# A change to a kernel

A Trainium2 kernel in Tile for eight cores. Each change is traced through the code before it is run; then its result is given, and at the end why.

## The inputs

From the reference program:

~~~python
kernel_name = 'mk_adaln_d1_jaxref_r4_297c4b'
~~~

The reference program's inputs, by name, type and shape, before any split over the cores:

~~~text
L0_attn_hidden_states: bfloat16 [2, 2048, 256]
L0_attn_ln_gamma: bfloat16 [256]
L0_attn_ln_beta: bfloat16 [256]
L0_attn_W_qkv: bfloat16 [768, 256]
L0_attn_b_qkv: bfloat16 [768]
L0_attn_W_out: bfloat16 [256, 256]
L0_attn_b_out: bfloat16 [256]
L0_ffn_gate_w: bfloat16 [8, 256]
L0_ffn_gate_b: bfloat16 [8]
L0_ffn_w1: bfloat16 [8, 256, 256]
L0_ffn_b1: bfloat16 [8, 256]
L0_ffn_w2: bfloat16 [8, 256, 256]
L0_ffn_b2: bfloat16 [8, 256]
L0_ffn_w3: bfloat16 [8, 256, 256]
L0_ffn_b3: bfloat16 [8, 256]
L0_c: bfloat16 [2, 256]
L0_wmod: bfloat16 [256, 1536]
~~~

## The kernel

This version passes the check below.

~~~python
import numpy as np
import concourse.bass as bass
import concourse.tile as tile
from concourse import mybir
from concourse.libnrt import (
    PhysicalAddress,
    get_dma_mask_from_physical,
    logical_to_physical_core_id,
)
from concourse.masks import make_identity
F32 = mybir.dt.float32
BF = mybir.dt.bfloat16
U32 = mybir.dt.uint32
ALU = mybir.AluOpType
ACTF = mybir.ActivationFunctionType
ET = mybir.EngineType
EPS = 1e-5
VW = 17
SLOT = 1024 + 4 * 16 * VW
BLOCKS = [(0, 0, 128), (1, 0, 128), (2, 0, 128), (3, 0, 64), (3, 64, 64)]
TORD = (0, 2, 1, 3)
RATE = 0.58
def input_shard_spec():
    return {
        "L0_attn_hidden_states": ("core_a", ("core_b", "hbm"), None),
        "L0_c": ("core_a", None),
    }
def _phys(arm, r):
    chip = arm.logical - arm.logical % 8
    return logical_to_physical_core_id(chip + r, arm.node_id_4, trn_type="TRN2")
def _engines(mask, n, taken=0):
    mine = [e for e in range(16) if (mask & ~taken) >> e & 1][:n]
    assert len(mine) == n
    return sum(1 << e for e in mine)
def kernel(tc, ins, outs):
    nc = tc.nc
    V, S, P, T = nc.vector, nc.scalar, nc.gpsimd, nc.tensor
    g = lambda n: ins["L0_" + n]
    x_d, c_d, wmod_d = g("attn_hidden_states"), g("c"), g("wmod")
    out_d = outs[0]
    nb = len(BLOCKS)
    with (
        tc.sbuf_pool(name="sb", bufs=1) as sb,
        tc.sbuf_pool(name="wk", bufs=2) as wk,
        tc.psum_pool(name="ps", bufs=1) as ps,
    ):
        rot = [6, 7]
        def bank(k, shape, dt=F32, name="bk"):
            return ps.tile(shape, dt, offset=2048 * k, name=name)
        def otile(shape, dt=F32):
            rot.append(rot.pop(0))
            return bank(rot[-1], shape, dt, "o")
        res = sb.tile([128, 4, 256], BF, name="res")
        gbuf = sb.tile([128, 4, 8, 256], BF, name="gbuf")
        cc = sb.tile([128, 2], BF, name="cc")
        nc.scalar.dma_start(out=cc[:], in_=c_d[0].rearrange("(c p) -> p c", p=128))
        xt = sb.tile([128, 4, 256], BF, name="xt")
        xv = x_d[0].rearrange("(t p) f -> p t f", p=128)
        nc.sync.dma_start(out=xt[:, 0:2], in_=xv[:, 0:2])
        wm = sb.tile([128, 2, 512], BF, name="wm")
        wm2 = sb.tile([128, 2, 1024], BF, name="wm2")
        wmv = wmod_d[:, :].rearrange("(c p) n -> p c n", p=128)
        nc.sync.dma_start(out=wm[:], in_=wmv[:, :, 0:512])
        nc.sync.dma_start(out=xt[:, 2:4], in_=xv[:, 2:4])
        wqkv = sb.tile([128, 6, 256], BF, name="wqkv")
        nc.sync.dma_start(out=wqkv[:], in_=g("attn_W_qkv")[:, :].rearrange("(n p) f -> p n f", p=128))
        pcol = sb.tile([128, 10], BF, name="pcol")
        nc.sync.dma_start(out=pcol[:, 0:2], in_=g("attn_ln_gamma")[:].rearrange("(c p) -> p c", p=128))
        nc.sync.dma_start(out=pcol[:, 2:4], in_=g("attn_ln_beta")[:].rearrange("(c p) -> p c", p=128))
        nc.sync.dma_start(out=pcol[:, 4:10], in_=g("attn_b_qkv")[:].rearrange("(c p) -> p c", p=128))
        tab = np.zeros((128, 14), np.float32)
        par = (np.arange(128) // 16) % 2
        tab[:, 0] = 0.25 * (par == 0)
        tab[:, 1] = 0.25 * (par == 1)
        tab[:, 2:10] = np.arange(8)
        for r in range(4):
            tab[32 * r : 32 * r + 32, 10 + r] = 1.0
        tab_d = nc.inline_tensor(tab)
        ct = sb.tile([128, 14], F32, name="ct")
        nc.sync.dma_start(ct[:], tab_d[:])
        nc.sync.dma_start(out=wm2[:], in_=wmv[:, :, 512:1536])
        wo = sb.tile([128, 2, 256], BF, name="wo")
        nc.sync.dma_start(out=wo[:], in_=g("attn_W_out")[:, :].rearrange("(n p) f -> p n f", p=128))
        rows = sb.tile([24, 256], BF, name="rows")
        nc.sync.dma_start(out=rows[0:8, :], in_=g("ffn_gate_w")[:, :])
        nc.sync.dma_start(out=rows[8:16, :], in_=g("ffn_b1")[:, :])
        nc.sync.dma_start(out=rows[16:24, :], in_=g("ffn_b2")[:, :])
        bo = sb.tile([128, 256], BF, name="bo")
        nc.sync.dma_start(out=bo[:], in_=g("attn_b_out")[:].partition_broadcast(128))
        gateb = sb.tile([128, 8], BF, name="gateb")
        nc.sync.dma_start(out=gateb[:], in_=g("ffn_gate_b")[:].partition_broadcast(128))
        brow = sb.tile([128, 2, 2, 128], BF, name="brow")
        nc.gpsimd.memset(brow[:], 0.0)
        for l, nm in enumerate(("ffn_b1", "ffn_b2")):
            for o in range(2):
                nc.sync.dma_start(out=brow[4 * o : 4 * o + 4, l],
                                  in_=g(nm)[:, o * 128 : o * 128 + 128].rearrange("(p j) f -> j p f", p=2))
        b3 = sb.tile([8, 256], BF, name="b3")
        nc.sync.dma_start(out=b3[:], in_=g("ffn_b3")[:, :])
        w1 = sb.tile([128, 8, 2, 256], BF, name="w1")
        w2 = sb.tile([128, 8, 2, 256], BF, name="w2")
        w3 = sb.tile([128, 8, 2, 256], BF, name="w3")
        order = tc.manual_schedule(engines={ET.PE, ET.Activation, ET.DVE, ET.Pool})
        order.__enter__()
        warm = sb.tile([128, 1], F32, name="warm")
        V.memset(warm[:], 0.0)
        S.activation(warm[:], warm[:], ACTF.Exp)
        nhalf = sb.tile([128, 4], F32, name="nhalf")
        V.memset(nhalf[:], -0.5)
        idb = sb.tile([128, 128], BF, name="idb")
        make_identity(nc, idb[:])
        kv0 = sb.tile([128, SLOT], BF, name="kv0")
        kvr = [sb.tile([128, SLOT], BF, name=f"kvr{d}") for d in range(3)]
        def vslot(t):
            return t[:, 1024:SLOT].rearrange("p (t h e) -> p t h e", t=4, h=16)
        P.memset(vslot(kv0)[:, :, :, 16:17], 1.0)
        idf = sb.tile([128, 128], F32, name="idf")
        make_identity(nc, idf[:])
        def rstd(dst, var, sl=slice(0, 128)):
            n = dst.shape[1]
            P.tensor_scalar(dst, var, EPS, None, op0=ALU.add)
            P.tensor_tensor(dst, dst, nhalf[sl, 0:n], op=ALU.pow)
        mv = sb.tile([128, 4, 2], F32, name="mv")
        rs = sb.tile([128, 4], F32, name="rs")
        def ln_stats(dst_mv, src):
            st = wk.tile([128, 6], F32, name="st", bufs=4)
            V.bn_stats(out=st[:], in_=src)
            V.bn_aggr(out=dst_mv, in_=st[:])
        for t in range(2):
            ln_stats(mv[:, t, :], xt[:, t, :])
        rstd(rs[:, 0:2], mv[:, 0:2, 1])
        nm1 = sb.tile([128, 1], F32, name="nm1")
        P.tensor_scalar(nm1[:], mv[:, 1, 0:1], rs[:, 1:2], -1.0, op0=ALU.mult, op1=ALU.mult)
        ex = sb.tile([128, 2], F32, name="ex")
        S.activation(ex[:], cc[:], ACTF.Exp, scale=-1.0)
        V.tensor_scalar(ex[:], ex[:], 1.0, None, op0=ALU.add)
        V.reciprocal(ex[:], ex[:])
        sbc = sb.tile([128, 2, 2, 128], BF, name="sbc")
        V.tensor_tensor(sbc[:, 0], ex[:].unsqueeze(2).to_broadcast([128, 2, 128]),
                        cc[:].unsqueeze(2).to_broadcast([128, 2, 128]), op=ALU.mult)
        shi = sbc[:, 0, :, 0]
        for t in range(2, 4):
            ln_stats(mv[:, t, :], xt[:, t, :])
        rstd(rs[:, 2:4], mv[:, 2:4, 1])
        colsa = sb.tile([128, 10], F32, name="colsa")
        V.tensor_copy(colsa[:], pcol[:])
        sa = sb.tile([128, 256], F32, name="sa")
        c1 = sb.tile([128, 256], F32, name="c1")
        pms = [bank(6, [128, 256], name="pm"), bank(7, [128, 256], name="pm")]
        for half in (1, 0):
            for k in range(2):
                T.matmul(pms[half][:], lhsT=sbc[:, 0, k, :], rhs=wm[:, k, half * 256 : half * 256 + 256], start=k == 0, stop=k == 1)
        n1 = sb.tile([128, 256], F32, name="n1")
        S.activation(n1[:], xt[:, 1, :], ACTF.Identity, bias=nm1[:], scale=rs[:, 1:2])
        V.tensor_scalar(c1[:], pms[1][:], 1.0, None, op0=ALU.add)
        S.copy(sa[:], pms[0][:])
        wT = sb.tile([128, 2, 768], BF, name="wT")
        wTr = sb.tile([128, 2, 512], BF, name="wTr")
        pw = [bank(c, [128, 768], BF, "pw") for c in range(2)]
        for c in range(2):
            for n in range(6):
                T.transpose(pw[c][:, n * 128 : n * 128 + 128], wqkv[:, n, c * 128 : c * 128 + 128], idb[:])
        for c in range(2):
            S.activation(wT[:, c, :], pw[c][:], ACTF.Copy, scale=colsa[:, c : c + 1])
        for c in range(2):
            S.copy(wTr[:, c, 0:256], pw[c][:, 0:256])
        h = sb.tile([128, 4, 256], F32, name="h")
        ys = sb.tile([128, 4, 256], BF, name="ys")
        xnT = sb.tile([128, 2, 4, 128], BF, name="xnT")
        qp = sb.tile([128, 2, 4, 2, 128], BF, name="qp")
        qz = [sb.tile([128, 4, 2, 2, 128], BF, name=f"qz{t}") for t in range(4)]
        bqc = sb.tile([128, 2], F32, name="bqc")
        mv2s, rs2s, nm2s = {}, {}, {}
        def stats(t):
            tmp = wk.tile([128, 256], F32, name="tmp")
            V.scalar_tensor_tensor(tmp[:], xt[:, t, :], mv[:, t, 0:1], c1[:], op0=ALU.subtract, op1=ALU.mult)
            V.scalar_tensor_tensor(h[:, t, :], tmp[:], rs[:, t : t + 1], sa[:], op0=ALU.mult, op1=ALU.add)
        def stats2(t):
            mv2s[t] = mv2 = wk.tile([128, 2], F32, name="mv2", bufs=4)
            rs2s[t] = rs2 = wk.tile([128, 1], F32, name="rs2", bufs=4)
            nm2s[t] = nm2 = wk.tile([128, 1], F32, name="nm2", bufs=4)
            ln_stats(mv2[:], h[:, t, :])
            V.tensor_scalar(rs2[:], mv2[:, 1:2], EPS, None, op0=ALU.add)
            P.tensor_tensor(rs2[:], rs2[:], nhalf[:, 0:1], op=ALU.pow)
            if t < 3:
                P.tensor_scalar(nm2[:], mv2[:, 0:1], rs2[:], -1.0, op0=ALU.mult, op1=ALU.mult)
        def norm2(t):
            if t < 3:
                S.activation(ys[:, t, :], h[:, t, :], ACTF.Identity, bias=nm2s[t][:], scale=rs2s[t][:])
            else:
                V.tensor_scalar(ys[:, t, :], h[:, t, :], mv2s[t][:, 0:1], rs2s[t][:], op0=ALU.subtract, op1=ALU.mult)
        turned = {}
        def turn(t):
            turned[t] = pt = bank(2 if t == 0 else 7, [128, 256], BF, "pt")
            for c in range(2):
                T.transpose(pt[:, c * 128 : c * 128 + 128], ys[:, t, c * 128 : c * 128 + 128], idb[:])
        def x_evac(t):
            V.tensor_copy(xnT[:, :, t, :], turned[t][:].rearrange("p (c q) -> p c q", c=2))
        def q_mm(t, pq):
            for n in range(2):
                for c in range(2):
                    T.matmul(pq[:, n * 128 : n * 128 + 128], lhsT=wT[:, c, n * 128 : n * 128 + 128],
                             rhs=xnT[:, c, t, :], start=c == 0, stop=c == 1)
        def q_evac(t, pq):
            for n in range(2):
                V.scalar_tensor_tensor(
                    qp[:, n, t], pq[:, n * 128 : n * 128 + 128].unsqueeze(1).to_broadcast([128, 2, 128]),
                    bqc[:, n : n + 1], ct[:, 0:2].unsqueeze(2).to_broadcast([128, 2, 128]),
                    op0=ALU.add, op1=ALU.mult)
        pkvs = {}
        def proj(t):
            if t == 0:
                pkvs["q"] = pq = bank(4, [128, 256], name="pq")
                q_mm(0, pq[:])
            if t == 0:
                pk, pv = bank(3, [128, 256], name="pk")[:], bank(5, [128, 256], name="pv")[:]
            else:
                pkv = bank((0, 5, 6, 6)[t], [128, 512], name="pkv")
                pk, pv = pkv[:, 0:256], pkv[:, 256:512]
            pkvs[t] = pk, pv
            for n in range(2):
                for c in range(2):
                    T.matmul(pk[:, n * 128 : n * 128 + 128], lhsT=wT[:, c, 256 + n * 128 : 384 + n * 128],
                             rhs=xnT[:, c, t, :], start=c == 0, stop=c == 1)
            for c in range(2):
                T.matmul(pv, lhsT=xnT[:, c, t, :], rhs=wT[:, c, 512:768], start=c == 0, stop=c == 1)
        def k_evac(t):
            (S.copy if t == 0 else V.tensor_copy)(kv0[:, 0:1024].rearrange("p (n q) -> p n q", n=2)[:, :, t * 128 : t * 128 + 128],
                          pkvs[t][0].rearrange("p (n q) -> p n q", n=2))
        def v_evac(t):
            (S.copy if t < 1 else V.tensor_copy)(
                vslot(kv0)[:, t, :, 0:16], pkvs[t][1].rearrange("p (h d) -> p h d", h=16))
        cctx = tc.collective(replica_groups=[list(range(8))], shared_outs=[k[:] for k in kvr] + [gbuf[:]], sems=3 + nb)
        cx = cctx.__enter__()
        def send():
            for arm in tc.SwitchCoreId([ET.Pool]):
                me = arm.logical % 8
                taken = 0
                for d in range(1, 4):
                    ph = _phys(arm, me ^ d)
                    m = _engines(get_dma_mask_from_physical(arm.pa.phys, ph), 5, taken)
                    taken |= m
                    pa = PhysicalAddress.from_phys(ph)
                    cx.remote_dma_fused([bass.RemoteDMATransfer(
                        dma_engine_mask=m, srcs=[kv0[:]],
                        dsts=[bass.Dst(kvr[d - 1][:], rid=pa.rid, pnc=pa.pnc, write_sem=cx.sems[d - 1].sem)])])
            for d in range(3):
                cx.wait_inc(cx.sems[d], 5, acquire=[kvr[d][:]])
        def slot(kt):
            return kv0[:] if kt < 4 else kvr[kt // 4 - 1][:]
        def kslot(n, kt):
            j = TORD[kt % 4]
            return slot(kt)[:, n * 512 + j * 128 : n * 512 + j * 128 + 128]
        cols = sb.tile([128, 2, 24], F32, name="cols")
        ga = sb.tile([128, 256], F32, name="ga")
        gb = sb.tile([128, 256], F32, name="gb")
        gbb = sb.tile([128, 256], BF, name="gbb")
        modc = sb.tile([128, 4], F32, name="modc")
        woT = sb.tile([128, 2, 256], BF, name="woT")
        boe = sb.tile([128, 256], F32, name="boe")
        base = sb.tile([128, 4, 256], F32, name="base")
        wtmp = sb.tile([128, 4, 2, 2, 32], BF, name="wtmp")
        ind = sb.tile([128, 8, 64], BF, name="ind")
        ones = sb.tile([128, 128], BF, name="ones")
        def setup():
            for w, nm in ((w1, "ffn_w1"), (w2, "ffn_w2"), (w3, "ffn_w3")):
                P.tensor_copy(w[0:1, 0, 0, 0:1], kvr[0][0:1, 0:1])
                nc.sync.dma_start(out=w[:], in_=g(nm)[:, :, :].rearrange("e (c p) o -> p e c o", p=128))
            sf = sb.tile([128, 2], F32, name="sf")
            V.tensor_tensor(sf[:], ex[:], cc[:], op=ALU.mult)
            V.tensor_tensor(sbc[:, 1], sf[:].unsqueeze(2).to_broadcast([128, 2, 128]), sbc[:, 0], op=ALU.subtract)
            for t in range(4):
                if t:
                    pq = otile([128, 256])
                    q_mm(t, pq[:])
                    q_evac(t, pq[:])
                    yield 0.8, -9
                for r in range(4):
                    V.tensor_scalar(qz[t][:, r], qp[:, :, t], ct[:, 10 + r : 11 + r], None, op0=ALU.mult)
                spread.add(t)
                yield 0.8, -9
            pm2 = otile([128, 2, 256])
            for i, off in enumerate((0, 768)):
                for k in range(4):
                    T.matmul(pm2[:, i], lhsT=sbc[:, k // 2, k % 2, :], rhs=wm2[:, k % 2, off : off + 256], start=k == 0, stop=k == 3)
            src = wk.tile([128, 2, 256], F32, name="gsrc")
            V.tensor_copy(src[:], pm2[:])
            sg = wk.tile([128, 2, 256], F32, name="sg")
            V.tensor_scalar(sg[:], src[:], 0.0, 2.0, op0=ALU.is_ge, op1=ALU.mult)
            V.tensor_scalar(sg[:], sg[:], -1.0, None, op0=ALU.add)
            V.scalar_tensor_tensor(src[:], src[:], -1.0, src[:], op0=ALU.mult, op1=ALU.max)
            for i, dst in enumerate((ga, gb)):
                V.scalar_tensor_tensor(dst[:], src[:, i], 0.25, sg[:, i], op0=ALU.max, op1=ALU.mult)
            yield 1.2, 0.3
            pv = otile([128, 2, 256], BF)
            for c in range(2):
                for n in range(2):
                    T.transpose(pv[:, c, n * 128 : n * 128 + 128], wqkv[:, 4 + n, c * 128 : c * 128 + 128], idb[:])
            V.tensor_copy(wTr[:, :, 256:512], pv[:])
            yield 1.2, 0.3
            woN = sb.tile([128, 2, 256], BF, name="woN")
            pw = otile([128, 2, 256], BF)
            for c in range(2):
                for n in range(2):
                    T.transpose(pw[:, c, n * 128 : n * 128 + 128], wo[:, n, c * 128 : c * 128 + 128], idb[:])
            V.tensor_copy(woN[:], pw[:])
            for i in range(4):
                V.tensor_copy(wtmp[:, i], wo[:, i % 2, :].rearrange("o (t r e) -> o r t e", t=2, r=4)[:, 2 * (i // 2) : 2 * (i // 2) + 2])
            yield 1.2, 0.3
            pbv = otile([128, 2])
            for n in range(2):
                for c in range(2):
                    T.matmul(pbv[:, n : n + 1], lhsT=wTr[:, c, 256 + n * 128 : 384 + n * 128], rhs=pcol[:, 2 + c : 3 + c],
                             start=c == 0, stop=c == 1)
            bvc = sb.tile([128, 2], F32, name="bvc")
            V.tensor_tensor(bvc[:], pbv[:], colsa[:, 8:10], op=ALU.add)
            bvb = sb.tile([128, 2, 128], BF, name="bvb")
            V.tensor_copy(bvb[:], bvc[:].unsqueeze(2).to_broadcast([128, 2, 128]))
            yield 0.6, -9
            pb = otile([128, 256])
            for c in range(2):
                T.matmul(pb[:], lhsT=bvb[:, c, :], rhs=woN[:, c, :], start=c == 0, stop=c == 1)
            V.tensor_tensor(boe[:], pb[:], bo[:], op=ALU.add)
            for t in range(4):
                P.tensor_tensor(base[:, t, :], h[:, t, :], boe[:], op=ALU.add)
                P.tensor_tensor(base[:, t, :], base[:, t, :], ga[:], op=ALU.mult)
                P.tensor_tensor(base[:, t, :], base[:, t, :], xt[:, t, :], op=ALU.add)
            yield 0.6, -9
            pw = otile([128, 2, 256], BF)
            for c in range(2):
                for n in range(2):
                    T.transpose(pw[:, c, n * 128 : n * 128 + 128], wtmp[:, 2 * c + n].rearrange("p a b c -> p (a b c)"), idb[:])
            V.tensor_tensor(woT[:], pw[:], ga[:].unsqueeze(1).to_broadcast([128, 2, 256]), op=ALU.mult)
            yield 0.6, -9
            pt = otile([128, 2, 24], BF)
            for c in range(2):
                T.transpose(pt[:, c, :], rows[:, c * 128 : c * 128 + 128], idb[0:24, 0:24])
            V.tensor_copy(cols[:], pt[:])
            yield 0.6, -9
            pc = otile([128, 4])
            for j in range(4):
                off = 256 + 128 * j
                for k in range(2):
                    T.matmul(pc[:, j : j + 1], lhsT=wm2[:, k, off : off + 128], rhs=shi[:, k : k + 1], start=k == 0, stop=k == 1)
            V.tensor_copy(modc[:, 0:2], pc[:, 0:2])
            V.tensor_scalar(modc[:, 2:4], pc[:, 2:4], 1.0, None, op0=ALU.add)
            V.tensor_copy(gbb[:], gb[:])
            V.tensor_copy(ind[:], idb[:, 0:8].unsqueeze(2).to_broadcast([128, 8, 64]))
            V.memset(ones[:], 1.0)
            V.tensor_tensor(b3[:], b3[:], gbb[0:8], op=ALU.mult)
            yield 0.6, -9
            for e in range(8):
                V.tensor_tensor(w3[:, e], w3[:, e], gbb[:].unsqueeze(1).to_broadcast([128, 2, 256]), op=ALU.mult)
                yield 0.6, -9
        sent = []
        def flush_out(b):
            blk, p0, nq = BLOCKS[b]
            inc = sent[b]
            cx.wait_inc(cx.sems[3 + b], inc, acquire=[gbuf[p0 : p0 + nq, blk]])
            od = out_d[:, :, :].rearrange("a (r b p) f -> b p (a r) f", r=4, p=128)
            nc.sync.dma_start(out=od[blk][p0 : p0 + nq], in_=gbuf[p0 : p0 + nq, blk])
        tail = []
        def finish(b):
            blk, p0, nq = BLOCKS[b]
            sl = slice(p0, p0 + nq)
            sent.append(cx.remote_dma_broadcast_einops(
                gbuf[sl, blk], res[sl, blk, :], remote_sem=cx.sems[3 + b], repeat="R p f -> S p R f"))
            if b:
                flush_out(b - 1)
            if b == nb - 1:
                flush_out(b)
        def post(b):
            blk, p0, nq = BLOCKS[b]
            sl = slice(p0, p0 + nq)
            cT = wk.tile([128, 4, 128], BF, name="cT")
            src = ctx[:, 0 : 4 * nq].rearrange("p (r q) -> p r q", r=4)
            V.tensor_copy(cT[:, :, 0:nq], src)
            yield 0.7, 0.3
            tp = otile([128, 16, 32], BF)
            for r in range(4):
                T.transpose(tp[sl, 4 * r : 4 * r + 4, :].rearrange("p a b -> p (a b)"), cT[:, r, 0:nq], idb[:])
            rden = wk.tile([128, 16], F32, name="rden")
            V.reciprocal(rden[sl], tp[sl, :, 16])
            cn = wk.tile([128, 16, 16], BF, name="cn")
            V.tensor_tensor(cn[sl], tp[sl, :, 0:16], rden[sl].unsqueeze(2).to_broadcast([nq, 16, 16]), op=ALU.mult)
            yield 0.6, 0.5
            tp2 = otile([128, 2, 128], BF)
            cnf = cn[sl].rearrange("p a b -> p (a b)")
            for c in range(2):
                T.transpose(tp2[:, c, 0:nq], cnf[:, c * 128 : c * 128 + 128], idb[sl, sl])
            cnT = wk.tile([128, 2, 128], BF, name="cnT")
            V.tensor_copy(cnT[:, :, 0:nq], tp2[:, :, 0:nq])
            yield 0.2, 0.5
            ao = otile([128, 256])
            for c in range(2):
                T.matmul(ao[sl], lhsT=cnT[:, c, 0:nq], rhs=woT[:, c, :], start=c == 0, stop=c == 1)
            x1 = wk.tile([128, 256], F32, name="x1", bufs=4)
            V.tensor_tensor(x1[sl], ao[sl], base[sl, blk, :], op=ALU.add)
            mv = wk.tile([128, 2], F32, name="mvp")
            st = wk.tile([128, 6], F32, name="stp")
            V.bn_stats(out=st[sl], in_=x1[sl])
            V.bn_aggr(out=mv[sl], in_=st[sl])
            rs = wk.tile([128, 1], F32, name="rsp")
            V.tensor_scalar(rs[sl], mv[sl, 1:2], EPS, None, op0=ALU.add)
            P.tensor_tensor(rs[sl], rs[sl], nhalf[sl, 0:1], op=ALU.pow)
            yield 1.2, 1.4
            z = wk.tile([128, 256], F32, name="z")
            V.tensor_scalar(z[sl], x1[sl], mv[sl, 0:1], rs[sl], op0=ALU.subtract, op1=ALU.mult)
            h2f = wk.tile([128, 2, 128], F32, name="h2f")
            h2 = wk.tile([128, 2, 128], BF, name="h2", bufs=4)
            for c in range(2):
                zt = otile([128, 128])
                T.transpose(zt[:, 0:nq], z[sl, c * 128 : c * 128 + 128], idf[sl, sl])
                V.tensor_scalar(h2f[:, c, 0:nq], zt[:, 0:nq], modc[:, 2 + c : 3 + c], modc[:, c : c + 1],
                                op0=ALU.mult, op1=ALU.add)
            V.tensor_copy(h2[:, :, 0:nq], h2f[:, :, 0:nq])
            yield 1.2, 0.9
            cw = wk.tile([128, 8], F32, name="cw", bufs=4)
            cwT = wk.tile([8, 128], BF, name="cwT", bufs=4)
            cwd = wk.tile([128, 8, 64], BF, name="cwd", bufs=2) if nq == 64 else None
            side.append(ffn(b, h2, x1, cw, cwT, cwd))
            yield 0, 0
            def gate():
                lgp = otile([128, 8])
                for c in range(2):
                    T.matmul(lgp[sl], lhsT=h2f[:, c, 0:nq], rhs=cols[:, c, 0:8], start=c == 0, stop=c == 1)
                lg = wk.tile([128, 8], F32, name="lg")
                V.tensor_tensor(lg[sl], lgp[sl], gateb[sl], op=ALU.add)
                mx = wk.tile([128, 8], F32, name="mx")
                V.max(out=mx[sl], in_=lg[sl])
                ix = wk.tile([128, 8], U32, name="ix")
                V.max_index(out=ix[sl], in_max=mx[sl], in_values=lg[sl])
                ixf = wk.tile([128, 2], F32, name="ixf")
                V.tensor_copy(ixf[sl], ix[sl, 0:2])
                nm = wk.tile([128, 1], F32, name="nm")
                V.tensor_scalar(nm[sl], mx[sl, 0:1], -1.0, None, op0=ALU.mult)
                pe = wk.tile([128, 8], F32, name="pe")
                den = wk.tile([128, 1], F32, name="den")
                S.activation(pe[sl], lg[sl], ACTF.Exp, bias=nm[sl], accum_out=den[sl])
                return pe, den, ixf
            def gate2(pe, den, ixf):
                V.reciprocal(den[sl], den[sl])
                m2 = wk.tile([128, 8], F32, name="m2")
                P.tensor_scalar(cw[sl], ct[sl, 2:10], ixf[sl, 0:1], pe[sl, 0:1], op0=ALU.is_equal, op1=ALU.mult)
                P.tensor_scalar(m2[sl], ct[sl, 2:10], ixf[sl, 1:2], pe[sl, 1:2], op0=ALU.is_equal, op1=ALU.mult)
                cwb = wk.tile([128, 8], BF, name="cwb")
                P.tensor_tensor(cw[sl], cw[sl], m2[sl], op=ALU.add)
                P.tensor_scalar(cw[sl], cw[sl], den[sl], None, op0=ALU.mult)
                P.tensor_copy(cwb[sl], cw[sl])
                return cwb
            def bias3(cwb):
                cwp = otile([8, 128], BF)
                T.transpose(cwp[:, 0:nq], cwb[sl], idb[sl, sl])
                V.tensor_copy(cwT[:, 0:nq], cwp[:, 0:nq])
            gt = gate()
            yield 0.9, 1.5
            cwb = gate2(*gt)
            if nq == 64:
                V.tensor_tensor(cwd[sl], cw[sl].unsqueeze(2).to_broadcast([64, 8, 64]),
                                idb[sl, sl].unsqueeze(1).to_broadcast([64, 8, 64]), op=ALU.mult)
            yield 0.1, 1.0
            bias3(cwb)
            yield 0.2, 0
        def ffn(b, h2, x1, cw, cwT, cwd):
            blk, p0, nq = BLOCKS[b]
            sl = slice(p0, p0 + nq)
            acc = wk.tile([128, 256], F32, name="acc", bufs=2)
            ep = 256 // nq
            count = [0]
            def layer(p, w, src, bcol):
                po = otile([128, ep, 2, nq])
                for j in range(ep):
                    for o in range(2):
                        for c in range(2):
                            T.matmul(po[:, j, o, :], lhsT=w[:, p * ep + j, c, o * 128 : o * 128 + 128],
                                     rhs=src(j)[:, c, 0:nq], start=c == 0, stop=c == 1)
                dst = wk.tile([128, ep, 2, nq], BF, name="hid", bufs=6)
                count[0] += 1
                for j in range(ep):
                    for o in range(2):
                        bias = cols[:, o, bcol + p * ep + j : bcol + p * ep + j + 1]
                        if tail and count[0] % 2:
                            S.activation(dst[:, j, o, :], po[:, j, o, :], ACTF.Relu, bias=bias)
                        else:
                            V.tensor_scalar(dst[:, j, o, :], po[:, j, o, :], bias, 0.0, op0=ALU.add, op1=ALU.max)
                return dst
            def layer3(e, srcs):
                po = otile([128, 2, 256])
                for j in range(2):
                    for c in range(2):
                        T.matmul(po[sl, j], lhsT=srcs[j][:, c, :], rhs=w3[:, e + j, c, :], start=c == 0, stop=c == 1)
                for j in range(2):
                    dst = res[sl, blk, :] if e + j == 7 else acc[sl]
                    V.scalar_tensor_tensor(dst, po[sl, j], cw[sl, e + j : e + j + 1], acc[sl], op0=ALU.mult, op1=ALU.add)
            def layer_m(p, w, l, src):
                po = otile([128, 2, 4, 64])
                flat = po[:].rearrange("p a b c -> p (a b c)")
                T.matmul(flat, lhsT=brow[:, l, p, :], rhs=ind[:].rearrange("p a b -> p (a b)"), start=True, stop=False)
                for j in range(4):
                    for o in range(2):
                        for c in range(2):
                            T.matmul(po[:, o, j, :], lhsT=w[:, p * 4 + j, c, o * 128 : o * 128 + 128],
                                     rhs=src(j)[:, c, 0:64], start=False, stop=(j, o, c) == (3, 1, 1))
                return po, wk.tile([128, 2, 4, 64], BF, name="hidm", bufs=6)
            h1, hh2 = {}, {}
            if nq == 64:
                assert tail
                for p in range(2):
                    po, h1[p] = layer_m(p, w1, 0, lambda j: h2[:])
                    S.activation(h1[p][:], po[:], ACTF.Relu)
                    yield 0, 0
                pcw = bank(4 if p0 else 3, [128, 8, 64], name="pcw")
                T.matmul(pcw[:].rearrange("p a b -> p (a b)"), lhsT=ones[sl, :], rhs=cwd[sl].rearrange("p a b -> p (a b)"),
                         start=True, stop=True)
                cwbc = wk.tile([128, 8, 64], BF, name="cwbc")
                S.copy(cwbc[:], pcw[:])
                yield 0, 0
                pz = bank(5 if p0 else 2, [128, 256], name="pz")
                for p in range(2):
                    po, hh2[p] = layer_m(p, w2, 1, lambda j: h1[p][:, :, j])
                    V.scalar_tensor_tensor(
                        hh2[p][:].rearrange("p o j t -> p o (j t)"), po[:].rearrange("p o j t -> p o (j t)"), 0.0,
                        cwbc[:, 4 * p : 4 * p + 4].rearrange("p j t -> p (j t)").unsqueeze(1).to_broadcast([128, 2, 256]),
                        op0=ALU.max, op1=ALU.mult)
                    yield 0, 0
                T.matmul(pz[sl], lhsT=cwT[:, 0:nq], rhs=b3[:], start=True, stop=False)
                for p in range(2):
                    for j in range(4):
                        for c in range(2):
                            T.matmul(pz[sl], lhsT=hh2[p][:, c, j, :], rhs=w3[:, 4 * p + j, c, :],
                                     start=False, stop=(p, j, c) == (1, 3, 1))
                    yield 0, 0
                V.tensor_tensor(res[sl, blk, :], pz[sl], x1[sl], op=ALU.add)
                finish(b)
                return
            np_ = 8 // ep
            for p in range(np_ + 2):
                if p < np_:
                    h1[p] = layer(p, w1, lambda j: h2[:], 8)
                    yield 1.04, -9
                if 1 <= p < np_ + 1:
                    hh2[p - 1] = layer(p - 1, w2, lambda j: h1[p - 1][:, j], 16)
                    yield 1.04, -9
                if p == 2:
                    pz = otile([128, 256])
                    T.matmul(pz[sl], lhsT=cwT[:, 0:nq], rhs=b3[:], start=True, stop=True)
                    V.tensor_tensor(acc[sl], pz[sl], x1[sl], op=ALU.add)
                if 2 <= p:
                    for k in range(0, ep, 2):
                        layer3((p - 2) * ep + k, [hh2[p - 2][:, k], hh2[p - 2][:, k + 1]])
                        yield 0.9, -9
            finish(b)
        jobs = []
        for b, (t, p0, nq) in enumerate(BLOCKS):
            w = 128 // nq
            jobs += [(b, tuple(range(kt, kt + w)), r) for kt in range(0, 16, w) for r in range(4)]
        units = []
        for b in range(nb):
            mine = [j for j in jobs if j[0] == b]
            while mine:
                n = 2 if len(units) % 2 or len(mine) in (2, 4) else 3
                units.append(mine[:n])
                mine = mine[n:]
        spread = set()
        side, chain = [setup()], []
        def qk(u, js, dense):
            sp = bank(3 * (u % 2), [128, 1024 if u % 2 else 1536], name="sp")
            cur = [[] for _ in js]
            for jj, (b, kts, r) in enumerate(js):
                t, p0, nq = BLOCKS[b]
                for k, kt in enumerate(kts):
                    for n in range(2):
                        o = jj * 512 + k * 4 * nq + n * 2 * nq
                        dst = sp[:, o : o + 2 * nq].rearrange("p (a q) -> p a q", a=2)
                        if dense and t in spread:
                            cur[jj].append((dst, kslot(n, kt), qz[t][:, r, n, :, p0 : p0 + nq]))
                        else:
                            cur[jj].append((dst, kslot(n, kt)[32 * r : 32 * r + 32, :],
                                            qp[32 * r : 32 * r + 32, n, t, :, p0 : p0 + nq]))
            for m in range(max(len(c) for c in cur)):
                for c in cur:
                    if m < len(c):
                        T.matmul(c[m][0], lhsT=c[m][1], rhs=c[m][2], start=True, stop=True)
            return sp
        def pvm(js, pt):
            for jj, (b, kts, r) in enumerate(js):
                t, p0, nq = BLOCKS[b]
                for k, kt in enumerate(kts):
                    for ii in range(4):
                        hd = 8 * (ii // 2) + 2 * r + ii % 2
                        o = jj * 512 + k * 4 * nq + ii * nq
                        T.matmul(ctx[32 * ii : 32 * ii + VW, r * nq : r * nq + nq],
                                 lhsT=vslot(slot(kt))[:, TORD[kt % 4], hd, :], rhs=pt[:, o : o + nq],
                                 start=kt == 0 and r == 0, stop=kt == 15, skip_group_check=True)
                if kts[-1] == 15 and r == 3:
                    gen = post(b)
                    chain.append(gen)
                    advance(gen, chain)
                    return True
        ready, clock = {}, {"t": 0.0, "dve": 0.0}
        def advance(gen, queue):
            w = next(gen, None)
            if w is None:
                queue.remove(gen)
                return False
            cost, lat = w
            clock["dve"] = max(clock["dve"], clock["t"] + 0.3) + cost
            ready[gen] = clock["dve"] + lat
            return True
        clock["c"] = 0.0
        def step():
            if chain and ready.get(chain[0], 0) <= clock["t"]:
                advance(chain[0], chain)
            setting = side and side[0].__name__ == "setup"
            clock["c"] = min(clock["c"] + (1.0 if setting else RATE), 2.0)
            if side and ready.get(side[0], 0) <= clock["t"] and clock["c"] >= 1.0:
                clock["c"] -= 1.0
                if not advance(side[0], side) and side:
                    advance(side[0], side)
        pend = []
        def unit(u):
            js = units[u]
            dense = u % 2 == 1 or not side or side[0].__name__ == "setup"
            sp = qk(u, js, dense)
            pt = wk.tile([128, 1536], BF, name="pt", bufs=6)
            n = 512 * len(js)
            S.activation(pt[:, 0:n], sp[:, 0:n], ACTF.Exp)
            if u % 2 == 0 and u > 4:
                while len(pend) > 1:
                    if pvm(*pend.pop(0)):
                        break
                clock["t"] += 0.6
            if u > 3:
                step()
            clock["t"] += 0.44 * n / 512 + 0.05 - (0.6 if u % 2 == 0 and u > 4 else 0)
            pend.append((js, pt))
        pb0 = bank(7, [128, 2], name="pb0")
        stats(0)
        P.tensor_tensor(n1[:], n1[:], c1[:], op=ALU.mult)
        stats2(0)
        P.tensor_tensor(h[:, 1, :], n1[:], sa[:], op=ALU.add)
        stats(2)
        stats2(2)
        stats(3)
        norm2(0)
        turn(0)
        for n in range(2):
            for c in range(2):
                T.matmul(pb0[:, n : n + 1], lhsT=wTr[:, c, n * 128 : n * 128 + 128], rhs=pcol[:, 2 + c : 3 + c],
                         start=c == 0, stop=c == 1)
        x_evac(0)
        stats2(1)
        V.tensor_tensor(bqc[:], pb0[:], colsa[:, 4:6], op=ALU.add)
        proj(0)
        norm2(2)
        turn(2)
        q_evac(0, pkvs["q"][:])
        x_evac(2)
        k_evac(0)
        norm2(1)
        v_evac(0)
        stats2(3)
        proj(2)
        unit(0)
        turn(1)
        x_evac(1)
        k_evac(2)
        v_evac(2)
        proj(1)
        norm2(3)
        unit(1)
        k_evac(1)
        v_evac(1)
        turn(3)
        x_evac(3)
        proj(3)
        k_evac(3)
        v_evac(3)
        send()
        ctx = bank(5, [128, 512], name="ctx")
        V.memset(ctx[:], 0.0)
        for u in range(2, len(units)):
            unit(u)
        for p in pend:
            pvm(*p)
        rot[:] = [6, 7, 0, 1]
        tail.append(True)
        while chain or side:
            for queue in (chain, side):
                for gen in queue[:2] if queue is chain else queue[:1]:
                    advance(gen, queue)
        order.__exit__(None, None, None)
        cctx.__exit__(None, None, None)
~~~

## The check

Each version is built for the chip and then run in the instruction-level simulator with its race detector on. The run must end, and the outputs must be finite and agree with the reference within bounds. A version can fail by a data race, a semaphore race, a deadlock, NaN or inf, wrong values, a read of memory that it has not written, or a refusal by the build. The simulator fills memory that was never written with NaN and refuses most reads of bytes that still belong to an earlier tile. Tile gives a tile its slot at its first write; tiles of one tag take their slots in the order in which the code first writes them, while other ready work may be reordered; a deadlock over slots is found when the kernel is built.

## Change 1, to the kernel above

~~~diff
--- before.py
+++ after.py
@@ -52,6 +52,12 @@
             return bank(rot[-1], shape, dt, "o")
         res = sb.tile([128, 4, 256], BF, name="res")
         gbuf = sb.tile([128, 4, 8, 256], BF, name="gbuf")
+        rslow = sb.tile([128, 4, 256], BF, name="rslow")
+        gslow = sb.tile([128, 4, 8, 256], BF, name="gslow")
+        rall = sb.tile([128, 4, 16], F32, name="rall")
+        flag = sb.tile([128, 2], BF, name="flag")
+        gflag = sb.tile([128, 8, 2], BF, name="gflag")
+        ok = sb.tile([1, 1], mybir.dt.int32, name="ok")
         cc = sb.tile([128, 2], BF, name="cc")
         nc.scalar.dma_start(out=cc[:], in_=c_d[0].rearrange("(c p) -> p c", p=128))
         xt = sb.tile([128, 4, 256], BF, name="xt")
@@ -105,6 +111,7 @@
         warm = sb.tile([128, 1], F32, name="warm")
         V.memset(warm[:], 0.0)
         S.activation(warm[:], warm[:], ACTF.Exp)
+        negsel = sb.tile([128, 16], F32, name="negsel")
         nhalf = sb.tile([128, 4], F32, name="nhalf")
         V.memset(nhalf[:], -0.5)
         idb = sb.tile([128, 128], BF, name="idb")
@@ -230,7 +237,7 @@
         def v_evac(t):
             (S.copy if t < 1 else V.tensor_copy)(
                 vslot(kv0)[:, t, :, 0:16], pkvs[t][1].rearrange("p (h d) -> p h d", h=16))
-        cctx = tc.collective(replica_groups=[list(range(8))], shared_outs=[k[:] for k in kvr] + [gbuf[:]], sems=3 + nb)
+        cctx = tc.collective(replica_groups=[list(range(8))], shared_outs=[k[:] for k in kvr] + [gbuf[:], gslow[:], gflag[:]], sems=5 + nb)
         cx = cctx.__enter__()
         def send():
             for arm in tc.SwitchCoreId([ET.Pool]):
@@ -283,9 +290,9 @@
             for i, off in enumerate((0, 768)):
                 for k in range(4):
                     T.matmul(pm2[:, i], lhsT=sbc[:, k // 2, k % 2, :], rhs=wm2[:, k % 2, off : off + 256], start=k == 0, stop=k == 3)
-            src = wk.tile([128, 2, 256], F32, name="gsrc")
+            src = wk.tile([128, 2, 256], F32, name="gsrc", bufs=1)
             V.tensor_copy(src[:], pm2[:])
-            sg = wk.tile([128, 2, 256], F32, name="sg")
+            sg = wk.tile([128, 2, 256], F32, name="sg", bufs=1)
             V.tensor_scalar(sg[:], src[:], 0.0, 2.0, op0=ALU.is_ge, op1=ALU.mult)
             V.tensor_scalar(sg[:], sg[:], -1.0, None, op0=ALU.add)
             V.scalar_tensor_tensor(src[:], src[:], -1.0, src[:], op0=ALU.mult, op1=ALU.max)
@@ -355,20 +362,99 @@
         sent = []
         def flush_out(b):
             blk, p0, nq = BLOCKS[b]
-            inc = sent[b]
-            cx.wait_inc(cx.sems[3 + b], inc, acquire=[gbuf[p0 : p0 + nq, blk]])
             od = out_d[:, :, :].rearrange("a (r b p) f -> b p (a r) f", r=4, p=128)
             nc.sync.dma_start(out=od[blk][p0 : p0 + nq], in_=gbuf[p0 : p0 + nq, blk])
         tail = []
         def finish(b):
+            if slow:
+                return
             blk, p0, nq = BLOCKS[b]
             sl = slice(p0, p0 + nq)
             sent.append(cx.remote_dma_broadcast_einops(
                 gbuf[sl, blk], res[sl, blk, :], remote_sem=cx.sems[3 + b], repeat="R p f -> S p R f"))
             if b:
                 flush_out(b - 1)
-            if b == nb - 1:
-                flush_out(b)
+            cx.wait_inc(cx.sems[3 + b], sent[b], acquire=[gbuf[sl, blk]])
+        slow = []
+        def guard():
+            cl = wk.tile([128, 64], F32, name="cl", bufs=1)
+            flat = rall[:].rearrange("p a b -> p (a b)")
+            c2 = wk.tile([128, 64], F32, name="c2", bufs=1)
+            P.tensor_scalar(cl[:], flat, 1e-20, None, op0=ALU.is_ge)
+            P.tensor_scalar(c2[:], flat, 1e20, None, op0=ALU.is_le)
+            P.tensor_tensor(c2[:], cl[:], c2[:], op=ALU.mult)
+            return c2
+        def guard2(c2):
+            V.tensor_reduce(flag[:, 0:1], c2[:], axis=mybir.AxisListType.X, op=ALU.min)
+            P.tensor_copy(flag[:, 1:2], flag[:, 0:1])
+            fsent = cx.remote_dma_broadcast_einops(
+                gflag[:], flag[:], remote_sem=cx.sems[3 + nb], repeat="R p f -> S p R f")
+            cx.wait_inc(cx.sems[3 + nb], fsent, acquire=[gflag[:]])
+        def verdict():
+            pf = otile([1, 16])
+            T.matmul(pf[:], lhsT=ones[:, 0:1], rhs=gflag[:].rearrange("p a b -> p (a b)"), start=True, stop=True)
+            okf = wk.tile([1, 1], F32, name="okf", bufs=1)
+            V.tensor_reduce(okf[:], pf[:], axis=mybir.AxisListType.X, op=ALU.min)
+            V.tensor_scalar(ok[:], okf[:], 127.5, None, op0=ALU.is_ge)
+        def redo():
+            slow.append(True)
+            V.tensor_scalar(negsel[:], idb[:, 0:16], -1.0, None, op0=ALU.mult)
+            V.tensor_tensor(negsel[:], negsel[:], idb[:, 16:32], op=ALU.subtract)
+            nonlocal ctx
+            for b, (t, p0, nq) in enumerate(BLOCKS):
+                ctx = bank(5, [128, 512], name="ctx")
+                V.memset(ctx[:], 0.0)
+                sl = slice(p0, p0 + nq)
+                m = wk.tile([128, 16], F32, name="rowmax")
+                part = wk.tile([128, 4], F32, name="part")
+                for hd in range(16):
+                    n, r, par_ = hd // 8, hd % 8 // 2, hd % 2
+                    for s in range(4):
+                        sp = bank(s, [128, 512], name="smax")
+                        T.matmul(sp[sl], lhsT=qz[t][:, r, n, par_, sl], rhs=slot(4 * s)[:, n * 512 : n * 512 + 512],
+                                 start=True, stop=True)
+                        V.tensor_reduce(part[sl, s : s + 1], sp[sl], axis=mybir.AxisListType.X, op=ALU.max)
+                    V.tensor_reduce(m[sl, hd : hd + 1], part[sl], axis=mybir.AxisListType.X, op=ALU.max)
+                mp = wk.tile([128, 128], BF, name="mparts")
+                V.memset(mp[:], 0.0)
+                V.tensor_copy(mp[sl, 0:16], m[sl])
+                V.tensor_tensor(m[sl], m[sl], mp[sl, 0:16], op=ALU.subtract)
+                V.tensor_copy(mp[sl, 16:32], m[sl])
+                mt = otile([128, 128], BF)
+                T.transpose(mt[:], mp[:], idb[:])
+                mz = wm2[:].rearrange("p a (b c) -> p (a b) c", c=128)
+                for hd in range(16):
+                    V.tensor_scalar(mz[:, hd, 0:nq], mt[:, sl], negsel[:, hd : hd + 1], None, op0=ALU.mult)
+                for kt in range(16):
+                    pts = []
+                    for r in range(4):
+                        sp = bank(r, [128, 4 * nq], name="sslow")
+                        for n in range(2):
+                            T.matmul(sp[:, n * 2 * nq : (n + 1) * 2 * nq].rearrange("p (a q) -> p a q", a=2),
+                                     lhsT=kslot(n, kt), rhs=qz[t][:, r, n, :, sl], start=True, stop=False)
+                            T.matmul(sp[:, n * 2 * nq : (n + 1) * 2 * nq].rearrange("p (a q) -> p a q", a=2),
+                                     lhsT=ones[:], rhs=mz[:, 8 * n + 2 * r : 8 * n + 2 * r + 2, 0:nq], start=False, stop=True)
+                        pt = wk.tile([128, 1536], BF, name="pt", bufs=6)
+                        S.activation(pt[:, 0 : 4 * nq], sp[:], ACTF.Exp)
+                        pts.append(pt)
+                    for r in range(4):
+                        for ii in range(4):
+                            hd = 8 * (ii // 2) + 2 * r + ii % 2
+                            T.matmul(ctx[32 * ii : 32 * ii + VW, r * nq : r * nq + nq],
+                                     lhsT=vslot(slot(kt))[:, TORD[kt % 4], hd, :], rhs=pts[r][:, ii * nq : ii * nq + nq],
+                                     start=kt == 0 and r == 0, stop=kt == 15, skip_group_check=True)
+                for _ in post(b):
+                    pass
+                for _ in side.pop():
+                    pass
+            inc = 0
+            for blk in range(4):
+                inc += cx.remote_dma_broadcast_einops(
+                    gslow[:, blk], rslow[:, blk, :], remote_sem=cx.sems[4 + nb], repeat="R p f -> S p R f")
+            cx.wait_inc(cx.sems[4 + nb], inc, acquire=[gslow[:]])
+            od = out_d[:, :, :].rearrange("a (r b p) f -> b p (a r) f", r=4, p=128)
+            for blk in range(4):
+                nc.sync.dma_start(out=od[blk], in_=gslow[:, blk])
         def post(b):
             blk, p0, nq = BLOCKS[b]
             sl = slice(p0, p0 + nq)
@@ -379,8 +465,10 @@
             tp = otile([128, 16, 32], BF)
             for r in range(4):
                 T.transpose(tp[sl, 4 * r : 4 * r + 4, :].rearrange("p a b -> p (a b)"), cT[:, r, 0:nq], idb[:])
-            rden = wk.tile([128, 16], F32, name="rden")
+            rden = rall[:, blk, :]
             V.reciprocal(rden[sl], tp[sl, :, 16])
+            if b == nb - 1 and not slow:
+                c2 = guard()
             cn = wk.tile([128, 16, 16], BF, name="cn")
             V.tensor_tensor(cn[sl], tp[sl, :, 0:16], rden[sl].unsqueeze(2).to_broadcast([nq, 16, 16]), op=ALU.mult)
             yield 0.6, 0.5
@@ -452,6 +540,8 @@
                 cwp = otile([8, 128], BF)
                 T.transpose(cwp[:, 0:nq], cwb[sl], idb[sl, sl])
                 V.tensor_copy(cwT[:, 0:nq], cwp[:, 0:nq])
+            if b == nb - 1 and not slow:
+                guard2(c2)
             gt = gate()
             yield 0.9, 1.5
             cwb = gate2(*gt)
@@ -490,7 +580,7 @@
                     for c in range(2):
                         T.matmul(po[sl, j], lhsT=srcs[j][:, c, :], rhs=w3[:, e + j, c, :], start=c == 0, stop=c == 1)
                 for j in range(2):
-                    dst = res[sl, blk, :] if e + j == 7 else acc[sl]
+                    dst = (rslow if slow else res)[sl, blk, :] if e + j == 7 else acc[sl]
                     V.scalar_tensor_tensor(dst, po[sl, j], cw[sl, e + j : e + j + 1], acc[sl], op0=ALU.mult, op1=ALU.add)
             def layer_m(p, w, l, src):
                 po = otile([128, 2, 4, 64])
@@ -530,7 +620,7 @@
                             T.matmul(pz[sl], lhsT=hh2[p][:, c, j, :], rhs=w3[:, 4 * p + j, c, :],
                                      start=False, stop=(p, j, c) == (1, 3, 1))
                     yield 0, 0
-                V.tensor_tensor(res[sl, blk, :], pz[sl], x1[sl], op=ALU.add)
+                V.tensor_tensor((rslow if slow else res)[sl, blk, :], pz[sl], x1[sl], op=ALU.add)
                 finish(b)
                 return
             np_ = 8 // ep
@@ -689,5 +779,11 @@
             for queue in (chain, side):
                 for gen in queue[:2] if queue is chain else queue[:1]:
                     advance(gen, queue)
+        verdict()
         order.__exit__(None, None, None)
+        okv = nc.values_load(ok[0:1, 0:1], min_val=0, max_val=1)
+        with tc.If(okv == 0) as cmp:
+            redo()
+        with cmp.Else():
+            flush_out(nb - 1)
         cctx.__exit__(None, None, None)
~~~

### Trace

1. Hunks in order.
- New `sb` tiles: `rslow` 2048 B, `gslow` 16384 B, `rall` 256 B, `flag` 4 B, `gflag` 32 B, `ok` 4 B per partition.
- `negsel` [128,16] F32, 64 B.
- `shared_outs` gains `gslow` and `gflag`; `sems` goes from 8 to 10.
- Tags `gsrc` and `sg` drop to one buffer.
- `flush_out` loses its wait. `finish` returns when `slow`, and now waits on `cx.sems[3 + b]` itself.
- New `guard`, `guard2`, `verdict` and `redo`, with tags `cl`, `c2`, `okf`, `rowmax`, `part`, `mparts`, PSUM names `smax` and `sslow`, and a second `ctx` on bank 5.
- `post`: `rden` becomes `rall[:, blk, :]`; `guard` and `guard2` are called for b = 4.
- `ffn` writes `rslow` when `slow`.
- End: `verdict()`, `values_load`, `If` with `redo`, `Else` with `flush_out(nb - 1)`.

2. Does SBUF still hold everything? Fixed tiles come to about 145192 B: `gbuf` and `gslow` 32768, three expert weights 24576, `kv0` and `kvr` 16896, `qz` 16384, and the rest. Rotating tiles come to about 60300 B: `pt` 6 x 3072 = 18432, `hid` and `hidm` 12288, `x1` 4096, the new tags 1188, and so on. The total is near 205500 B. The Trainium skill's SBUF page gives about 208 KiB usable, 212992 B. The margin is about 7 KiB, helped by the 4096 B from `gsrc` and `sg`. Each of those two tags has one tile, so one buffer delays nothing.

3. Do the semaphore indices fit? Results use 3..7, flags use `3 + nb` = 8, the slow path uses `4 + nb` = 9; ten exist. Each index has its own increments, and index 9 is waited on only at the sum of its four broadcasts. No wait can be met by a part of another transfer's count.

4. The removed wait. Formerly `flush_out(b)` waited and then copied. Now, for b = 0, `finish` broadcasts and waits on sems[3]. For b = 1 it broadcasts, runs `flush_out(0)` (acquired one call earlier), then waits on sems[4]. For b = 4 it broadcasts, flushes 3 and waits on sems[7]. Block 4 is flushed only in the `Else`, after that wait with `acquire=[gbuf[sl, blk]]`. Every copy out of `gbuf` therefore follows its own acquire.

5. Can the earlier waits lock the cores together? A core waiting for block b has already issued its own block b. A peer needs only block b-1 from the others to get that far. The program order of sends and waits is the same on all eight cores, `guard2` included: the flag broadcast precedes its wait. By induction over the sends, each wait is eventually met; the cost is stalls.

6. Who writes `rall` before `guard`? Blocks 0, 1 and 2 write all 128 partitions of their column. Block 3 in the list writes partitions 0..63 of `rall[:, 3]`, and block 4 writes 64..127. In `post(4)` the line `V.reciprocal(rden[sl], tp[sl, :, 16])` stands before `c2 = guard()`, so all 64 columns are filled. `c2` is a local of that generator and survives its yields to `guard2(c2)`.

7. Are the guard operands legal? The Pool ops read SBUF only. `flag[:, 0:1]` is a bf16 output of a `min` reduction over zeros and ones; no sum is accumulated in low precision, and both values are exact. Whether the builder objects to a bf16 output of a minimum is not in the printed lines. `flag[:, 1:2]` is copied before the broadcast, and `gflag` [128,8,2] fits `"R p f -> S p R f"` with f = 2.

8. `verdict`. `ones` was set in `setup`, which has finished by then. The matmul has K = 128, M = 1, N = 16, and sums 128 flags into each fp32 column. An all-good run gives 128, and 128 >= 127.5 makes `ok` 1. VectorE reads the PSUM result, which is permitted, and writes int32 to SBUF. The same eight flags reach every core, so all cores take the same branch.

9. Would the test inputs fall into `redo`? The unchanged kernel's plain exponentials agree with the reference, so denominators are ordinary positive sums over 2048 keys. A reciprocal outside 1e-20..1e20 is not plausible on such inputs. `Else` runs, but `redo` must still build.

10. Names in `redo`. `nonlocal ctx` binds to the kernel's later `ctx`, and precedes its first use inside the function. `tail` is nonempty, so `assert tail` holds. `post(b)` appends one `ffn` to an empty `side`, and `side.pop()` drains it. `finish` returns early, so neither `sent` nor indices 3..7 are touched again.

11. Shapes in `redo`. `mz` views `wm2` [128,2,1024] as [128,16,128]; `wm2` was last needed in `setup`. Head `hd` maps to n = hd // 8, r = hd % 8 // 2, parity hd % 2, which matches `hd = 8 * (ii // 2) + 2 * r + ii % 2`. `negsel` has -1 at rows hd and 16 + hd, so `ones` times `mz` gives minus the high and low parts of the row maximum. Each `sslow` is 512 fp32 at most, one bank.

12. Does the n = 1 `start=True` spoil n = 0 in that bank? The PSUM page of the Trainium skill says the first matmul of a group clears bits over the bank, not data. The n = 0 pair has already accumulated by then, so its columns stay. The groups are not interleaved.

13. A slot cycle in `redo`, where manual order is over? For b = 3, `pz` may take bank 2 early and hold it until the `w3` matmuls. Those need `o` tiles on 6, 7, 0, 1. `smax` and `sslow` of b = 4 use 0 and 1 too, and each is released after one VectorE or ScalarE read into `part` or `pt`. Tiles of one tag take their slots in the order in which the code first writes them, so on banks 0 and 1 the `o` tiles of b = 3 go ahead of those of b = 4. `pt` has six slots for four live tiles, and `ctx` on bank 5 is free after `cT`. For b = 4 `pz` shares bank 5, but it depends on `cwT`, which follows the `ctx` read. No cycle appears.

14. Remote transfers and a wait inside the `If` are taken by all cores or none. `gslow` is only written remotely and read after its wait. How the collective's exit treats an untaken branch is not printed.

15. Weighing: the riskiest access on the executed path is the last copy from `gbuf` in the `Else`, closed by `cx.wait_inc(cx.sems[3 + b], sent[b], acquire=[gbuf[sl, blk]])`. What remains is builder acceptance of the branch with remote sends and of the bf16 minimum. No printed line fails, so the forecast is a pass.

Verdict before the run: it passes the check (chance of passing: 69 in 100).

### Result

The version passed the check.

## Why change 1 passed

A near version deadlocked:

~~~text
concourse.bass_interp.DeadlockException: Deadlock detected!
Tile pz_5223 (needed by I-5264, InstMatmult from kernel.py::615) is waiting for a slot of tag 'offset=10240 bytes=2048 bufs=1 align_bytes=32' of pool 'ps' (bufs=1); all of that tag's slots are held by ctx_1928.
If the tiles on a line above must be live at the same time, raise bufs= for their tag or give some of them another tag.
If tiles on the same bytes must be live at the same time, give one of them other bytes, for example with offset= or a larger ring window.
Core 0, ins I-5265, InstMatmult from kernel.py::619 deadlocked waiting for instruction I-5264, InstMatmult from kernel.py::615 to start in instruction I-5265
[cut]
~~~

From that version to this one:

~~~diff
--- before.py
+++ after.py
@@ -363,6 +363,4 @@
         def flush_out(b):
             blk, p0, nq = BLOCKS[b]
-            inc = sent[b]
-            cx.wait_inc(cx.sems[3 + b], inc, acquire=[gbuf[p0 : p0 + nq, blk]])
             od = out_d[:, :, :].rearrange("a (r b p) f -> b p (a r) f", r=4, p=128)
             nc.sync.dma_start(out=od[blk][p0 : p0 + nq], in_=gbuf[p0 : p0 + nq, blk])
@@ -377,4 +375,5 @@
             if b:
                 flush_out(b - 1)
+            cx.wait_inc(cx.sems[3 + b], sent[b], acquire=[gbuf[sl, blk]])
         slow = []
         def guard():
@@ -402,6 +401,8 @@
             V.tensor_scalar(negsel[:], idb[:, 0:16], -1.0, None, op0=ALU.mult)
             V.tensor_tensor(negsel[:], negsel[:], idb[:, 16:32], op=ALU.subtract)
-            V.memset(ctx[:], 0.0)
+            nonlocal ctx
             for b, (t, p0, nq) in enumerate(BLOCKS):
+                ctx = bank(5, [128, 512], name="ctx")
+                V.memset(ctx[:], 0.0)
                 sl = slice(p0, p0 + nq)
                 m = wk.tile([128, 16], F32, name="rowmax")
~~~

The fragile place is PSUM bank 5. The main path's `ctx = bank(5, [128, 512], name="ctx")` and the last block's `pz = bank(5 if p0 else 2, [128, 256], name="pz")` share one slot, and `bufs=1`. A tile keeps its slot until its last access.

The near version had `redo` clear that same tile with `V.memset(ctx[:], 0.0)` before its block loop and use it for every block. The last accesses of `ctx_1928` then lay inside the `If`, which comes after the whole drain loop and `verdict()`. The `pz` of block 4, written earlier in the code, needed a slot that only `redo` could give back. The message says this: `pz_5223` waits for `offset=10240`, held by `ctx_1928`. 10240 is 2048 x 5. The message does not say which path's `pz` this is; the code leaves only the main path's, since it is first written ahead of the `If`, and tiles of one tag take their slots in that order.

Here `nonlocal ctx` and `ctx = bank(5, [128, 512], name="ctx")` inside the block loop give each fallback block its own tile. The main tile's last reader is then the `V.tensor_copy(cT[:, :, 0:nq], src)` of block 4, so the slot is free before `pz` is first written. The other lines that differ move `cx.wait_inc` from `flush_out` to `finish`; that call holds no engine and acquires only `gbuf`, so it has no part in this slot. The rule comes from the message and the code: a single-slot tile accessed in a later region blocks every tile on its bytes in between.

On a chip. No chip run of this version is shown, and a pass in the simulator leaves that open.

The trace in hindsight. The forecast was right, but its reasons missed the main risk. Step 13 released `ctx` only within `redo` ("`ctx` on bank 5 is free after `cT`"); the clash of the main `ctx` with the main path's `pz` was never examined. Step 10 read `nonlocal ctx` only as a name binding.

Step 5 is false: "the cost is stalls". `cx.wait_inc` on these `cx.sems` without `block_collective=True` itself executes nothing and holds no engine; later accesses to the acquired buffer wait.

The totals of step 2 recount to 145192 and 60300 bytes. The result settles step 7's doubt on the bf16 minimum and the builder part of steps 14 and 15. By step 9's reasoning the `redo` arm was built but probably not run.

To carry over. When a fallback branch reuses a PSUM tile of the main path, check every tile on the same bytes between the two: a late access keeps the slot held. A fresh tile in the branch ends the first one's life at its own last reader.
